# A change to a kernel

A Trainium2 kernel in Tile. Each change is traced through the code before it is run; then its result is given, and at the end why.

## The inputs

From the reference program:

~~~python
kernel_name = 'mk_metaformer_d2_conv_nchw128_67af74'
~~~

The reference program's inputs, by name, type and shape:

~~~text
x: float32 [4, 128, 128, 128]
L0_conv_w_off: float32 [18, 128, 3, 3]
L0_conv_w_conv: float32 [128, 128, 3, 3]
L0_ffn_router_w: float32 [128, 8]
L0_ffn_router_b: float32 [8]
L0_ffn_expert_w: float32 [8, 128, 128]
L0_ffn_expert_b: float32 [8, 128]
L1_conv_alphas: float32 [128, 128]
L1_conv_betas: float32 [128, 128]
L1_ffn_gate_w: float32 [64, 128]
L1_ffn_gate_b: float32 [64]
L1_ffn_weight1: float32 [64, 129, 512]
L1_ffn_weight2: float32 [64, 513, 128]
~~~

## The kernel

This version passes the check below. Parts that the changes do not touch are left out, as marked.

~~~python
from contextlib import ExitStack
import concourse.bass as bass
import concourse.tile as tile
from concourse import mybir
from concourse.masks import make_identity
from concourse._compat import with_exitstack
F32 = mybir.dt.float32
I32 = mybir.dt.int32
U32 = mybir.dt.uint32
AF = mybir.ActivationFunctionType
ALU = mybir.AluOpType
AX = mybir.AxisListType
PSUM = bass.MemoryType.PSUM
DRAM = bass.MemoryType.DRAM
P = 128
NB = 4
NTOK = P * P
E0 = 8
E1 = 64
RUNS = 64
HID = 512
NJ = HID // P
TOPK = 8
KEPT = TOPK // 2
EC = 4
NC = E1 // EC
LATE = NB - 1
TAPS = 9
EPS_C = 1e-6
EPS_T = 1e-5
RB = 8
CB = 16
TW = P + 1
TC = P + 2
OWN = 9
LEFT = (
# ... lines 37 to 43 left out
AHEAD = 7
BANKS = 6
BLOCK = 64
FILL = "fill"
DONE = "done"
class InOrder:
    def __init__(self, tc, engine):
        self.tc, self.engine = tc, engine
    def __getattr__(self, name):
        issue = getattr(self.engine, name)
        def issued(*args, **kwargs):
            return self.tc.keep_in_program_order(issue(*args, **kwargs))
        return issued
class Engines:
    def __init__(self, tc):
        nc = tc.nc
        self.tensor, self.vector = InOrder(tc, nc.tensor), InOrder(tc, nc.vector)
        self.scalar, self.gpsimd = InOrder(tc, nc.scalar), InOrder(tc, nc.gpsimd)
        self.sync = InOrder(tc, nc.sync)
class Turns:
    def __init__(self):
        self.slot = 0
        self.hop = 1
        self.routed = 0
        self.paused = False
        self.jobs = []
        self.filled = {}
    def start(self, job, wait=0, later=False):
        self.jobs.append([job, self.slot + wait, False, later])
    def resume(self, one):
        what = next(one[0], DONE)
        if what is DONE:
            self.jobs.remove(one)
            return False
        one[2] = what is FILL
        one[1] = self.slot + (0 if one[2] else what)
        return True
    def steps(self):
        for one in self.jobs[:]:
            while one[1] <= self.slot and not one[2]:
                if not self.resume(one):
                    break
    def fill(self):
        self.filled[self.slot] = self.filled.get(self.slot, 0) + 1
    def fills(self, spare):
        for one in sorted(self.jobs, key=lambda one: one[3]):
            while one[2]:
                taken = sum(self.filled.get(self.slot - i, 0) for i in range(self.hop))
                if taken + spare >= BANKS or self.filled.get(self.slot, 0) + 2 >= BANKS:
                    return
                self.fill()
                if not self.resume(one):
                    break
def row_groups():
    groups = []
    for g in range(31):
        y, z = 1 + 2 * g, 126 - 2 * g
        groups.append(([y, y + 1, z, z + 1], [3, 2, 1, 0], [(0, y, 2), (2, z, 2)]))
    groups.append(([63, 64, 65, 0], [2, 1, 0, 3], [(0, 63, 3), (3, 0, 1)]))
    return groups
def runs_of(runs, first, step):
    if len({n for _, _, n in runs}) > 1:
        return [(slice(s, s + n), first(y, n)) for s, y, n in runs]
    (_, y, n), (_, z, _) = runs
    ap = first(y, n)
    dims = list(ap.ap)
    return [
        (
            slice(0, 2 * n),
            bass.AP(ap.tensor, ap.offset, [dims[0], [(z - y) * step, 2]] + dims[1:]),
        )
    ]
# ... lines 116 to 132 left out
):
    nc = tc.nc
    out_cm = out.rearrange("b c h w -> b c (h w)")
    const = ctx.enter_context(tc.tile_pool(name="const", bufs=1))
    dram = ctx.enter_context(tc.tile_pool(name="dram", bufs=1, space=DRAM))
    ident = const.tile([P, P], F32, name="ident")
    make_identity(nc, ident)
    eps_c = const.tile([P, 1], F32, name="eps_c")
    nc.vector.memset(eps_c, EPS_C)
    eps_t = const.tile([P, 1], F32, name="eps_t")
    nc.vector.memset(eps_t, EPS_T)
    x2_d = [dram.tile([NTOK, P], F32, name=f"x2_d{b}") for b in range(NB)]
    def x2_cols(b):
        return x2_d[b].rearrange("(x y) c -> x (y c)", y=P)
    best = [const.tile([P, RUNS, TOPK], F32, name=f"best{i}") for i in range(2)]
    best_at = [const.tile([P, RUNS, TOPK], U32, name=f"best_at{i}") for i in range(2)]
    nmax = [const.tile([P, P // 4], F32, name=f"nmax{i}") for i in range(2)]
    esum = [const.tile([P, P // 4], F32, name=f"esum{i}") for i in range(2)]
    iota = const.tile([P, RUNS * TOPK], F32, name="iota")
    token = [const.tile([P, KEPT], F32, name=f"token{b}") for b in range(NB)]
    index = [const.tile([P, KEPT], I32, name=f"index{b}") for b in range(NB)]
    val = [const.tile([P, KEPT], F32, name=f"val{b}") for b in range(NB)]
    with ExitStack() as main:
        wts = main.enter_context(tc.tile_pool(name="wts", bufs=1))
        phase_a, sampling = (main.enter_context(ExitStack()) for _ in range(2))
        pa = phase_a.enter_context(tc.tile_pool(name="pa", bufs=2, side="right"))
        pt = phase_a.enter_context(tc.tile_pool(name="pt", bufs=1, side="right"))
        pb = main.enter_context(tc.tile_pool(name="pb", bufs=2))
        pw = sampling.enter_context(tc.tile_pool(name="pw", bufs=2))
        pg = sampling.enter_context(tc.tile_pool(name="pg", bufs=AHEAD))
        p_x = main.enter_context(tc.tile_pool(name="p_x", bufs=BANKS, space=PSUM))
        p_s = main.enter_context(tc.tile_pool(name="p_s", bufs=1, space=PSUM))
        tabs = main.enter_context(tc.tile_pool(name="tabs", bufs=2, space=DRAM))
        def bank(shape, name):
            return p_x.tile(shape, F32, name=name, tag="bank")
        eng = Engines(tc)
        turns = Turns()
        sums = p_s.tile([P, 4, P], F32, name="sums")
        spread = p_s.tile([P, 2, 4, 4 * TAPS], F32, name="spread")
        class Image:
            def __init__(self, b):
                self.b = b
                self.table = tabs.tile([TW * TC, 2 * P], F32, name=f"table{b}", tag="table")
                self.grid = self.table.rearrange("(i j) e -> i j e", j=TC)
                self.index = pw.tile([P, P, TAPS], I32, name=f"index{b}", tag="index")
                self.weight = {}
                self.xc = {}
                self.z = {}
                self.tails = {}
                self.read = self.normed = self.continued = self.sent = 0
                self.offsets = self.placed = self.known = 0
                self.left = 0
            def load(self, t):
                self.xc[t] = pa.tile([P, RB, P], F32, name="xc", tag="xc")
                eng.sync.dma_start(
                    out=self.xc[t], in_=x[self.b, :, t * RB : (t + 1) * RB, :]
                )
            def border(self):
                eng.sync.dma_start(
                    out=self.grid[0:P, 0 : TC : TC - 1, :],
                    in_=zeros.unsqueeze(1).to_broadcast([P, 2, 2 * P]),
                )
                eng.sync.dma_start(
                    out=self.grid[P:TW, 0 : TC : TC - 1, :],
                    in_=zeros[0:1].unsqueeze(1).to_broadcast([1, 2, 2 * P]),
                )
        first = Image(0)
        first.load(0)
        first.load(1)
        woff_sb = wts.tile([P, 3, P // 2], F32, name="woff_sb")
        nc.vector.memset(woff_sb, 0.0)
        nc.sync.dma_start(out=woff_sb[:, :, 0 : 6 * TAPS], in_=w_off)
        wconv_sb = wts.tile([P, TAPS, P], F32, name="wconv_sb")
        nc.sync.dma_start(out=wconv_sb, in_=w_conv)
        rw_sb = wts.tile([P, E0], F32, name="rw_sb")
        nc.sync.dma_start(out=rw_sb, in_=router_w)
        rb_bc = wts.tile([P, E0], F32, name="rb_bc")
        nc.sync.dma_start(out=rb_bc, in_=router_b.unsqueeze(0).to_broadcast([P, E0]))
        ew_sb = wts.tile([P, E0, P], F32, name="ew_sb")
        nc.sync.dma_start(out=ew_sb, in_=expert_w.rearrange("e d c -> d e c"))
        eb_sb = wts.tile([4 * E0, 4, P], F32, name="eb_sb")
        nc.vector.memset(eb_sb, 0.0)
        for s in range(4):
            nc.sync.dma_start(out=eb_sb[s * E0 : (s + 1) * E0, s, :], in_=expert_b)
        zeros = wts.tile([P, 2 * P], F32, name="zeros")
        nc.vector.memset(zeros, 0.0)
        pads = [wts.tile([P, 4, P + 2], F32, name=f"pad{i}") for i in range(4)]
        for pad in pads:
            nc.vector.memset(pad, 0.0)
        aT_sb = wts.tile([P, P], F32, name="aT_sb")
        nc.sync.dma_start(out=aT_sb, in_=alphas)
        gwT_sb = wts.tile([P, 2 * E1], F32, name="gwT_sb")
        gb_sb = wts.tile([P, 1], F32, name="gb_sb")
        for h in range(2):
            nc.sync.dma_start(out=gwT_sb[:, h * E1 : (h + 1) * E1], in_=gate_w)
            nc.sync.dma_start(out=gb_sb[h * E1 : (h + 1) * E1], in_=gate_b.unsqueeze(1))
        flip = wts.tile([P, P], F32, name="flip")
        nc.gpsimd.memset(flip, 0.0)
# ... lines 231 to 240 left out
        iota_i = pb.tile([P, RUNS * TOPK], I32, name="iota_i", tag="junk", bufs=1)
        nc.gpsimd.iota(iota_i, pattern=[[1, RUNS * TOPK]], base=0, channel_multiplier=0)
        nc.vector.tensor_copy(iota, iota_i)
        by_i = wts.tile([P, CB, 3, 3], I32, name="by_i")
        nc.gpsimd.iota(by_i, pattern=[[1, CB], [1, 3], [0, 3]], base=0, channel_multiplier=0)
        by = wts.tile([P, CB, TAPS], F32, name="by")
        nc.vector.tensor_copy(by, by_i.rearrange("p y a b -> p y (a b)"))
        bx_i = wts.tile([P, 3, 3], I32, name="bx_i")
        nc.gpsimd.iota(bx_i, pattern=[[0, 3], [1, 3]], base=0, channel_multiplier=1)
        bx = wts.tile([P, TAPS], F32, name="bx")
        nc.vector.tensor_copy(bx, bx_i.rearrange("p a b -> p (a b)"))
        e_i = wts.tile([P, E0], I32, name="e_i")
        nc.gpsimd.iota(e_i, pattern=[[1, E0]], base=0, channel_multiplier=0)
        e_f = wts.tile([P, E0], F32, name="e_f")
        nc.vector.tensor_copy(e_f, e_i)
        def stats_tile(pool, n, tag):
            return pool.tile([P, n, 2], F32, name=f"{tag}_mv", tag=f"{tag}_mv")
        def stats(pool, src, mv, tag):
            st = pool.tile([P, 6], F32, name=f"{tag}_st", tag=f"{tag}_st")
            eng.vector.bn_stats(st, src)
            eng.vector.bn_aggr(mv, st)
        def scales(pool, mv, n, eps, tag):
            r = pool.tile([P, n], F32, name=f"{tag}_rs", tag=f"{tag}_rs")
            eng.scalar.activation(r, mv[:, :, 1], AF.Sqrt, bias=eps)
            yield 1
            eng.vector.reciprocal(r, r)
            nb = pool.tile([P, n], F32, name=f"{tag}_nb", tag=f"{tag}_nb")
            eng.vector.scalar_tensor_tensor(nb, mv[:, :, 0], -1.0, r, ALU.mult, ALU.mult)
            return r, nb
        def normalise(src, dst, n, rn):
            r, nb = rn
            for i in range(n):
                eng.scalar.activation(
                    dst(i), src(i), AF.Identity, bias=nb[:, i : i + 1], scale=r[:, i : i + 1]
                )
        def transposes(src, n, by=None):
            tr = bank([P, n, P], "tr")
            for i in range(n):
                if by is None:
                    eng.tensor.transpose(tr[:, i, :], src(i), ident)
                else:
                    eng.tensor.matmul(
                        tr[:, i, :], lhsT=src(i), rhs=by, is_transpose=True, start=True, stop=True
                    )
            return tr
        centre = wts.tile([P, P], F32, name="centre")
        eng.vector.tensor_scalar(centre, ident, -1.0 / P, None, ALU.add)
        for w in [rw_sb] + [ew_sb[:, 4 * h : 4 * h + 4, :] for h in range(2)]:
            pw_c = bank(list(w.shape), "centred")
            eng.tensor.matmul(pw_c, lhsT=centre, rhs=w, start=True, stop=True)
            eng.scalar.copy(w, pw_c)
        def block(im, t):
            while im.continued < t - 1 or im.sent < t - 1 or im.read < 2 * t:
                yield 1
            last = t == P // RB
            ent = pa.tile([P, RB + 1, P], F32, name=f"ent{im.b}_{t}", tag="ent")
            if t == 0:
                eng.vector.memset(ent[:, 0, :], 0.0)
            if last:
                eng.vector.memset(ent[:, 1, :], 0.0)
            else:
                if t == 0 and 0 not in im.xc:
                    im.load(0)
                xc = im.xc.pop(t)
                if (t + 1) * RB < P and t + 1 not in im.xc:
                    im.load(t + 1)
            im.tails[t] = ent[:, RB, :]
            halves, padded = [], []
            def half(h):
# ... lines 310 to 314 left out
                raw = pa.tile([P, 4, P], F32, name="raw", tag="raw")
# ... lines 316 to 333 left out
            def offsets():
# ... lines 335 to 349 left out
                os = pa.tile([P, 4, P], F32, name="os", tag="os", bufs=1)
# ... lines 351 to 363 left out
                if i0 == 0:
                    im.z[q] = pa.tile([P, CB + 2, 6 * TAPS], F32, name=f"z{im.b}_{q}", tag="z")
# ... lines 366 to 405 left out
        def axis_of(pos, which):
            lo = pt.tile([P, CB, TAPS], F32, name=f"lo{which}", tag=f"lo{which}")
            li = pt.tile([P, CB, TAPS], I32, name=f"li{which}", tag="li")
            up = pt.tile([P, CB, TAPS], F32, name=f"up{which}", tag="up")
            w = pt.tile([P, 2, CB, TAPS], F32, name=f"w{which}", tag=f"w{which}")
# ... lines 411 to 422 left out
        def positions(im, q):
# ... lines 424 to 427 left out
            off = pt.tile([P, CB, 2 * TAPS], F32, name="off", tag="off")
# ... lines 429 to 433 left out
            py = pt.tile([P, CB, TAPS], F32, name="py", tag="py")
# ... lines 435 to 437 left out
            px = pt.tile([P, CB, TAPS], F32, name="px", tag="px")
# ... lines 439 to 446 left out
            im.weight[q] = pw.tile(
# ... lines 448 to 457 left out
        def table_of(im, pitch):
            base = turns.slot
            im.left = P // RB + 1 + P // CB
            for t in range(P // RB + 1):
                while turns.slot < base + int(t * pitch):
                    yield 1
                turns.start(block(im, t))
        class Group:
            def __init__(self, im, number, rows, minus, runs):
                self.im, self.b, self.number = im, im.b, number
                self.rows, self.minus, self.runs = rows, minus, runs
            def begin(self):
                self.xg = pb.tile([P, 4, P], F32, name="xg", tag="xg")
                for s, rows in runs_of(
                    self.runs,
                    lambda y, n: x[self.b, :, y : y + n, :].rearrange("c y x -> c (y x)"),
                    P,
                ):
                    eng.sync.dma_start(
                        out=self.xg[:, s, :].rearrange("p s x -> p (s x)"), in_=rows
                    )
            def weights(self, parity):
                self.w = spread[:, parity]
                for s, y, n in self.runs:
                    while n:
                        c = min(n, CB - y % CB)
                        w = self.im.weight[y // CB][:, y % CB : y % CB + c]
                        eng.scalar.copy(
                            self.w[:, s : s + c], w.rearrange("p y k s -> p y (k s)")
                        )
                        s, y, n = s + c, y + c, n - c
            def convolved(self, k0, sT):
                yield 1
                if k0 == 0:
                    eng.tensor.matmul(sums, lhsT=ident, rhs=self.xg, start=True, stop=False)
                for i in range(3):
                    eng.tensor.matmul(
                        sums,
                        lhsT=wconv_sb[:, k0 + i, :],
                        rhs=sT[:, i],
                        start=False,
                        stop=(k0 + i + 1 == TAPS),
                    )
# ... lines 501 to 506 left out
            def __init__(self, group, s):
                self.group, self.s = group, s
                self.y = group.rows[s]
        class Chunk:
            def __init__(self, row, k0):
                self.row, self.k0 = row, k0
                self.shared = k0 > 0
            def gather(self):
                self.g = pg.tile([P, 3, 4, P], F32, name="g", tag="g")
                for i in range(3):
                    k = self.k0 + i
                    eng.gpsimd.indirect_dma_start(
                        out=self.g[:, i].rearrange("p s c -> p (s c)"),
                        out_offset=None,
                        in_=self.row.group.im.table,
                        in_offset=bass.IndirectOffsetOnAxis(
                            ap=self.row.group.im.index[:, self.row.y, k : k + 1], axis=0
                        ),
                    )
            def weighted(self):
                n = 2 if self.shared else 3
                gf = self.g[:, 0:n].rearrange("p k s c -> p (k s) c")
                w = self.row.group.w[:, self.row.s, 4 * self.k0 : 4 * (self.k0 + n)]
                eng.vector.tensor_tensor(
                    gf, gf, w.unsqueeze(2).to_broadcast(list(gf.shape)), ALU.mult
                )
            def weighted_too(self):
                g, y = self.g[:, 2], self.row.y
                w = self.row.group.im.weight[y // CB]
                for v in range(4):
                    eng.scalar.activation(
                        g[:, v, :], g[:, v, :], AF.Copy, scale=w[:, y % CB, self.k0 + 2, v : v + 1]
                    )
            def summed(self):
                self.tr = bank([P, 3, P], "trg")
                for i in range(3):
                    for v in range(4):
                        eng.tensor.matmul(
                            self.tr[:, i, :],
                            lhsT=self.g[:, i, v, :],
                            rhs=ident,
                            is_transpose=True,
                            start=(v == 0),
                            stop=(v == 3),
                        )
            def moved(self):
                group, s = self.row.group, self.row.s
                if s == 0:
                    group.sT = pb.tile([P, 3, 4, P], F32, name="sT", tag="sT")
                eng.scalar.copy(group.sT[:, :, s, :], self.tr)
                if s == 3:
                    turns.start(group.convolved(self.k0, group.sT))
        exps = []
        def mixed(group):
            b, minus, runs = group.b, group.minus, group.runs
            x1T = pb.tile([P, 4, P], F32, name="x1T", tag="x1T", bufs=3)
# ... lines 563 to 567 left out
            x1 = pb.tile([P, 4, P], F32, name="x1", tag="x1", bufs=4)
# ... lines 569 to 577 left out
            for s in range(4):
                eng.tensor.matmul(pl[:, s, :], lhsT=x1T[:, s, :], rhs=rw_sb, start=True, stop=True)
            yield 1
            rs = pb.tile([P, 4], F32, name="b_rs", tag="b_rs")
# ... lines 582 to 585 left out
            lg = pb.tile([P, 4, E0], F32, name="lg", tag="lg")
# ... lines 587 to 589 left out
            m8 = pb.tile([P, 4, E0], F32, name="m8", tag="m8")
            i8 = pb.tile([P, 4, E0], U32, name="i8", tag="i8")
            for s in range(4):
                eng.vector.max(out=m8[:, s, :], in_=lg[:, s, :])
            share = pb.tile([P, 4, 2], F32, name="share", tag="share")
            e2 = pb.tile([P, 4], F32, name="e2", tag="e2")
# ... lines 596 to 602 left out
            ix = pb.tile([P, 4, 2], F32, name="ix", tag="ix")
            eng.vector.tensor_copy(ix, i8[:, :, 0:2])
            yield 1
            eng.vector.tensor_scalar(share[:, :, 0], e2, 1.0, None, ALU.add)
            eng.vector.reciprocal(share[:, :, 0], share[:, :, 0])
            eng.vector.tensor_tensor(share[:, :, 1], e2, share[:, :, 0], ALU.mult)
            oh = pb.tile([P, 4, 2, E0], F32, name="oh", tag="oh")
            eng.vector.tensor_tensor(
# ... lines 611 to 616 left out
            eng.vector.tensor_tensor(
                oh.rearrange("p s j e -> p (s j) e"),
                oh.rearrange("p s j e -> p (s j) e"),
                share.rearrange("p s j -> p (s j)").unsqueeze(2).to_broadcast([P, 8, E0]),
                ALU.mult,
            )
            gate = pb.tile([P, 4, E0], F32, name="gate", tag="gate")
            eng.vector.tensor_tensor(gate, oh[:, :, 0, :], oh[:, :, 1, :], ALU.add)
            scaled = pb.tile([P, 4, E0], F32, name="scaled", tag="scaled")
# ... lines 626 to 631 left out
            gT = pb.tile([4 * E0, P], F32, name="gT", tag="gT")
# ... lines 633 to 635 left out
            def experts():
                for n in range(9):
# ... lines 638 to 640 left out
                    eng.tensor.matmul(
                        pe,
                        lhsT=x1T[:, (n - 1) // 2, :] if n else gT,
                        rhs=ew_sb[:, 4 * h : 4 * h + 4, :] if n else eb_sb,
                        start=True,
                        stop=True,
                    )
                    filled.append((turns.slot + turns.hop, pe))
                    yield 1
            turns.start(experts())
            mv = stats_tile(pb, 4, "c")
            for n in range(9):
                yield 1
                while not filled or filled[0][0] > turns.slot:
                    yield 1
                pe = filled.pop(0)[1]
# ... lines 657 to 674 left out
            xn1 = pb.tile([P, 4, P], F32, name="xn1", tag="xn1", bufs=1)
# ... lines 676 to 680 left out
            xfT = pb.tile([P, 4, P], F32, name="xfT", tag="xfT", bufs=1)
# ... lines 682 to 685 left out
            for s in range(4):
                eng.tensor.matmul(
                    ps[:, s, :], lhsT=xfT[:, minus[s], :], rhs=aT_sb, start=True, stop=True
                )
            yield turns.hop
            x2 = pb.tile([P, 4, P], F32, name="x2", tag="x2", bufs=2)
# ... lines 692 to 699 left out
            for s, rows in runs_of(runs, lambda y, n: x2_cols(b)[:, y * P : (y + n) * P], P):
                eng.sync.dma_start(out=rows, in_=x2[:, s, :].rearrange("p s c -> p (s c)"))
            yield 1
            tn2 = pb.tile([P, 4, P], F32, name="tn2", tag="tn2", bufs=1)
# ... lines 704 to 708 left out
            tn2T = pb.tile([P, 4, P], F32, name="tn2T", tag="tn2T", bufs=1)
# ... lines 710 to 713 left out
            pq = bank([P, 4, P], "pq")
            eng.tensor.matmul(pq, lhsT=gwT_sb, rhs=tn2T, start=True, stop=True)
            yield turns.hop
            if len(exps) > 1:
                exponentials()
            lq = pb.tile([P, 4, P], F32, name="lq", tag="lq")
# ... lines 720 to 728 left out
            g = slice(group.number, group.number + 1)
            low = nmax[p][:, g]
            eng.vector.tensor_tensor(low, tops[0][:, 0:1], tops[1][:, 0:1], ALU.max)
            eng.vector.tensor_scalar(low, low, -1.0, None, ALU.mult)
            last = group.number + 1 == len(groups)
            exps.append((lq, low, esum[p][:, g], b if last else None))
            if turns.routed == NB * len(groups):
                yield 1
                exponentials()
        def exponentials():
            while exps:
                logits, low, total, image = exps.pop(0)
                eng.scalar.activation(logits, logits, AF.Exp, bias=low, accum_out=total)
                if image is not None:
                    turns.start(chosen(image), 1)
                if image == NB - 1:
                    turns.paused = False
        def chosen(b):
            p = b % 2
            small = lambda name, n=KEPT, dtype=F32: pb.tile([P, n], dtype, name=name, tag=name, bufs=1)
            found = best[p].rearrange("p r k -> p (r k)")
            m8, i8 = small("top8", TOPK), small("top8_at", TOPK, U32)
            eng.vector.max(out=m8, in_=found)
            eng.vector.max_index(out=i8, in_max=m8, in_values=found)
            yield 1
            if b + 1 == NB:
                ending.depth += 1 + len(LEFT)
                ending.weights.load(ending.depth - 1)
            place, row, top = small("place"), token[b], small("top")
            for h in range(2):
                half, mine = slice(h * E1, (h + 1) * E1), slice(h * KEPT, (h + 1) * KEPT)
                eng.vector.tensor_copy(place[half], i8[half, mine])
# ... lines 761 to 767 left out
            for k in range(KEPT):
                junk = pb.tile([P, RUNS * TOPK], F32, name="junk", tag="junk", bufs=1)
# ... lines 770 to 780 left out
            def floor_of(n):
                eng.vector.tensor_scalar(over, n[0], n[1], None, ALU.mult)
                eng.vector.tensor_copy(whole, over)
                eng.vector.tensor_copy(run, whole)
                eng.vector.tensor_tensor(over, run, over, ALU.is_gt)
                eng.vector.tensor_tensor(run, run, over, ALU.subtract)
            if b + 1 == NB:
                ending.weights.load(ending.depth)
            floor_of((place, 1.0 / TOPK))
            yield 1
# ... lines 791 to 807 left out
        class Weights:
            def __init__(self, room):
                self.room, self.tiles, self.loaded = room, {}, 0
            def load(self, upto):
                while self.loaded < min(upto, 2 * NC):
                    i = self.loaded
                    layer, c = divmod(i, NC)
                    some = slice(c * EC, (c + 1) * EC)
                    if layer:
                        src = weight2[some, 0:HID, :].rearrange("e (p j) o -> p e (j o)", j=NJ)
                    else:
                        src = weight1[some, 0:P, :].rearrange("e d h -> d e h")
                    rooms = self.room(i)
                    if not isinstance(rooms, list):
                        rooms = [rooms]
                    e = 0
                    self.tiles[i] = []
                    for room in rooms:
                        n = room.shape[1]
                        eng.sync.dma_start(out=room, in_=src[:, e : e + n, :])
                        self.tiles[i] += [room[:, k, :] for k in range(n)]
                        e += n
                    self.loaded += 1
        class Experts:
            def __init__(self, bs, weights, depth, pace):
                self.bs, self.weights, self.depth, self.pace = bs, weights, depth, pace
                m = self.m = len(bs)
                self.given = late.tile([P, E1 * m + 32], F32, name="given", tag="given", bufs=1)
                eng.vector.memset(self.given, 0.0)
                self.units = late.tile([P, NJ, E1 * m + 32], F32, name="units", tag="units", bufs=1)
                eng.vector.memset(self.units[:, :, E1 * m :], 0.0)
                self.outT = late.tile([P, m, 2, E1], F32, name="outT", tag="outT", bufs=1)
                self.streams = depth
                self.tok, self.share, self.done = {}, {}, []
            def lead(self):
                return AHEAD + 2 if turns.hop > 1 else 0
            def start(self):
                turns.start(self.inputs(), later=True)
                turns.start(self.network(), later=True)
            def inputs(self):
                for b in self.bs:
                    yield from self.taken(b)
            def taken(self, b):
                while b not in known:
                    yield 1
                yield self.lead()
                tok = self.tok[b] = late.tile([P, KEPT, P], F32, name=f"tok{b}", tag=f"tok{b % LATE}", bufs=1)
                for k in range(KEPT):
                    eng.gpsimd.indirect_dma_start(
                        out=tok[:, k, :],
                        out_offset=None,
                        in_=x2_d[b],
                        in_offset=bass.IndirectOffsetOnAxis(ap=index[b][:, k : k + 1], axis=0),
                    )
                if self.lead():
                    yield 4
                mv = stats_tile(late, KEPT, "e")
                for k in range(KEPT):
                    stats(late, tok[:, k, :], mv[:, k, :], "e")
                yield 1
                rn = yield from scales(late, mv, KEPT, eps_t, "e")
                yield 1
                tn = late.tile([P, KEPT, P], F32, name="tn", tag="two", bufs=3)
                normalise(lambda k: tok[:, k, :], lambda k: tn[:, k, :], KEPT, rn)
                yield 1
                eng.vector.tensor_tensor(
                    tn, tn, val[b].unsqueeze(2).to_broadcast([P, KEPT, P]), ALU.mult
                )
                sum4 = late.tile([P, P], F32, name="sum4", tag="one")
# ... lines 877 to 890 left out
                share = self.share[b] = late.tile(
                    [P, KEPT, P], F32, name=f"share{b}", tag=f"share{b % LATE}", bufs=1
                )
                for k in range(KEPT):
                    wide = late.tile([P, P], F32, name="wide", tag="one")
# ... lines 896 to 901 left out
                    same = late.tile([P, P, KEPT], F32, name="same", tag="two", bufs=3)
# ... lines 903 to 910 left out
                    )
                    eng.vector.tensor_reduce(share[:, k, :], same, AX.X, ALU.add)
            def network(self):
                m, weights, done = self.m, self.weights, self.done
                while not pooled.issuperset(self.bs):
                    yield 1
                def first_layer(c):
                    while c not in weights.tiles:
                        yield 1
                    yield FILL
                    ph = bank([P, HID], "ph")
                    w1 = weights.tiles.pop(c)
                    for e in range(EC):
                        at = m * (c * EC + e)
                        eng.tensor.matmul(
                            ph[32 * e : 32 * e + 32, :],
                            lhsT=self.given[:, at : at + 32],
                            rhs=w1[e],
                            start=True,
                            stop=True,
                        )
                    yield turns.hop
                    weights.load(c + 1 + self.depth)
                    hidden = late.tile([P, HID], F32, name="hidden", tag="two", bufs=3)
                    eng.scalar.copy(hidden, ph)
# ... lines 936 to 952 left out
                    )
                    done.append(c)
                def second_layer(c):
                    while NC + c + 1 not in weights.tiles:
                        yield 1
                    yield FILL
                    po = bank([P, 2, P], "po2")
                    for i in range(2):
                        w2 = weights.tiles.pop(NC + c + i)
                        for j in range(NJ):
                            for e in range(EC):
# ... lines 964 to 971 left out
                    yield turns.hop
                    weights.load(NC + c + 2 + self.depth)
                    outs = late.tile([P, 2, P], F32, name="outs", tag="two", bufs=3)
                    eng.scalar.copy(outs, po)
# ... lines 976 to 984 left out
                    for h in range(2):
# ... lines 986 to 990 left out
                        )
                    done.append(c)
                for c in range(NC):
                    turns.start(first_layer(c), later=True)
                    yield self.pace
                while len(done) < NC:
                    yield 1
                some = self.units[:, :, 0 : E1 * m]
                eng.scalar.activation(some, some, AF.Gelu)
                yield 1
                for c in range(0, NC, 2):
                    turns.start(second_layer(c), later=True)
                    yield 2 * self.pace
                while len(done) < NC + NC // 2:
                    yield 1
                for b in self.bs:
                    turns.start(self.give(b), later=True)
                    yield self.pace
                while len(done) < NC + NC // 2 + m:
                    yield 1
                tiles = [(b, t) for b in self.bs for t in range(P // RB)]
                for i in range(self.streams):
                    turns.start(self.sent(tiles[i :: self.streams]), later=True)
            def give(self, b):
                tok, share = self.tok[b], self.share[b]
                yield FILL
                px = bank([P, P], "px")
# ... lines 1018 to 1021 left out
                outs = late.tile([P, P], F32, name="outs", tag="one")
# ... lines 1023 to 1026 left out
                for k in range(KEPT):
                    eng.tensor.matmul(
                        four[:, k, :], lhsT=share[:, k, :], rhs=outs, start=True, stop=True
                    )
                yield turns.hop
                eng.vector.tensor_tensor(tok, tok, four, ALU.add)
                yield self.lead()
                for k in range(KEPT):
                    if k and self.lead():
                        yield 1
                    eng.gpsimd.indirect_dma_start(
                        out=x2_d[b],
                        out_offset=bass.IndirectOffsetOnAxis(ap=index[b][:, k : k + 1], axis=0),
                        in_=tok[:, k, :],
                        in_offset=None,
                    )
                if self.lead():
                    yield 3
                self.done.append(b)
            def sent(self, tiles):
                def load(b, t):
                    xt = self.part()
                    eng.sync.dma_start(
                        out=xt.rearrange("p i c -> p (i c)"),
                        in_=x2_cols(b)[:, t * RB * P : (t + 1) * RB * P],
                    )
                    return xt
                def turned(g, xt, ob, filled, done):
                    yield FILL
                    pf = bank([P, HID], "pf")
                    for i in range(4):
                        some = slice(i * P, (i + 1) * P)
                        eng.tensor.transpose(pf[:, some], xt[:, g, some], ident)
                    filled.append(g)
                    yield turns.hop
                    if g == 0:
                        eng.scalar.copy(ob[:, g, :], pf)
                    else:
                        eng.vector.tensor_copy(ob[:, g, :], pf)
                    done.append(g)
                ahead = None
                for n, (b, t) in enumerate(tiles):
                    while turns.paused:
                        yield 1
                    if ahead is None:
                        ahead = load(b, t)
                        if self.lead():
                            yield 2
                    xt, ob, filled, done = ahead, self.part(), [], []
                    for g in range(2):
                        turns.start(turned(g, xt, ob, filled, done), later=True)
                    while len(filled) < 2:
                        yield 1
                    ahead = None
                    if n + 1 < len(tiles) and not turns.paused:
                        ahead = load(*tiles[n + 1])
                    while len(done) < 2:
                        yield 1
                    if self.lead():
                        yield 1
                    (eng.sync if self.lead() else eng.scalar).dma_start(
                        out=out_cm[b, :, t * RB * P : (t + 1) * RB * P],
                        in_=ob.rearrange("p i x -> p (i x)"),
                    )
        class Ending(Experts):
            def network(self):
                weights, done = self.weights, self.done
                (b,) = self.bs
                alone = [late.tile([P, NC // 2, EC, 32], F32, name="w", tag="w", bufs=4) for _ in range(2)]
                for z in alone:
                    eng.vector.memset(z, 0.0)
                while b not in pooled:
                    yield 1
                for i, z in enumerate(alone):
                    h = NC // 2
                    flat = z.rearrange("p c e z -> p (c e z)")
                    column = flat[:, i * h : i * h + 1]
                    column = bass.AP(
                        column.tensor, column.offset, [column.ap[0], [EC * 32 + 1, h], [32, EC]]
                    )
                    eng.vector.tensor_copy(
                        column,
                        self.given[:, i * h * EC : (i + 1) * h * EC].rearrange(
                            "p (c e) -> p c e", e=EC
# ... lines 1111 to 1113 left out
                for c in range(NC):
                    w1 = weights.tiles.pop(c)
                    for e in range(EC):
                        eng.tensor.matmul(
# ... lines 1118 to 1122 left out
                        )
                    weights.load(c + 1 + self.depth)
                    yield 1
                hidden = late.tile([P, HID], F32, name="hidden", tag="two", bufs=3)
# ... lines 1127 to 1145 left out
                def outputs(c):
                    po = bank([P, 4, P], "po2")
                    for i in range(4):
                        while NC + c + i not in weights.tiles:
                            yield 1
                        w2 = weights.tiles.pop(NC + c + i)
                        for j in range(NJ):
                            for e in range(EC):
# ... lines 1154 to 1160 left out
                                )
                        weights.load(NC + c + i + 1 + self.depth)
                    yield 1
                    outs = late.tile([P, 4, P], F32, name="outs", tag="two", bufs=3)
# ... lines 1165 to 1174 left out
                    for h in range(2):
# ... lines 1176 to 1180 left out
                        )
                    done.append(c)
                for c in range(0, NC, 4):
                    turns.start(outputs(c), later=True)
                    yield 1
                while len(done) < 4:
                    yield 1
                turns.start(self.give(b), later=True)
                while len(done) < 5:
                    yield 1
                tiles = [(b, t) for t in range(P // RB)]
                for i in range(self.streams):
                    turns.start(self.sent(tiles[i :: self.streams]), later=True)
        groups = row_groups()
        slots = len(groups) * 12
        total = NB * slots
        images = {0: first}
        first.border()
        turns.start(table_of(first, pitch=5))
        while turns.jobs:
            turns.steps()
            turns.fills(0)
            turns.slot += 1
        def biases():
            for whole, bias, to, n in (
                (HID, weight1[:, P, :], b1T, NJ),
                (P, weight2[:, HID, :], b2T.unsqueeze(1), 1),
            ):
                rows = late.tile([E1, whole], F32, name="rows", tag="two", bufs=3)
                eng.sync.dma_start(out=rows, in_=bias)
                yield 3
                yield FILL
                pbt = bank([P, n, E1], "pbt")
                for j in range(n):
                    eng.tensor.transpose(
                        pbt[:, j, :],
                        rows.rearrange("e (p j) -> e j p", j=n)[:, j, :],
                        ident[:E1, :E1],
                    )
                yield turns.hop
                eng.vector.tensor_copy(to, pbt)
        def in_turn():
            for b in range(NB):
                for number, (rows_of, minus, runs) in enumerate(groups):
                    if b in images and images[b].left:
                        raise ValueError("a table is late")
                    group = Group(images[b], number, rows_of, minus, runs)
# ... lines 1228 to 1236 left out
        turns.hop = 2
        start = turns.slot + 2
        chunk[0].row.group.weights(0)
        n = -1
        while n < total + 3 or turns.jobs:
            turns.slot = start + n
            b, k = divmod(n, slots)
            if k == 0 and b + 1 < NB:
                images[b + 1] = Image(b + 1)
                images[b + 1].border()
                pitch = (slots - AHEAD - BLOCK) / (P // RB)
                turns.start(table_of(images[b + 1], pitch))
            if n + 1 < total:
                chunk[n + 1].weighted()
            if 0 <= n - 2 < total:
                chunk[n - 2].moved()
            turns.steps()
            if n >= 0 and n + 3 < total and (n + 3) % 12 == 0:
                chunk[n + 3].row.group.weights((n + 3) // 12 % 2)
            if n + 1 < total and chunk[n + 1].shared:
                chunk[n + 1].weighted_too()
            if 0 <= n < total:
                chunk[n].summed()
                turns.fill()
            turns.fills(0)
            if n == LATE * slots:
                phase_a.close()
                late = main.enter_context(tc.tile_pool(name="late", bufs=2, side="right"))
                b1T = late.tile([P, NJ, E1], F32, name="b1T", tag="b1T", bufs=1)
                b2T = late.tile([P, E1], F32, name="b2T", tag="b2T", bufs=1)
                turns.start(biases(), later=True)
                part = lambda: late.tile([P, 2, HID], F32, name="w", tag="w", bufs=4)
                middle = Experts(range(LATE), Weights(lambda i: [part(), part()]), 2, 2)
                middle.part = part
                middle.weights.load(2)
                middle.start()
            if 0 <= n - 2 < total:
                chunk[n - 2] = None
            if 0 <= n and len(chunk) < total:
                chunk.append(next(source))
            n += 1
            if n == total - 6:
                turns.paused = True
            if n == total + 2:
                turns.hop = 1
                sampling.close()
                own = main.enter_context(tc.tile_pool(name="own", bufs=OWN))
                flat = lambda w: w[:, 0:8, :].rearrange("p (n q) c -> p n (q c)", q=4)
                others = [
                    [pad.rearrange("p y x -> p (y x)")[:, 0:HID].unsqueeze(1) for pad in pads],
                    [(late, f"{tile}{b}") for tile in ("tok", "share") for b in (1, 2)],
                    [flat(wconv_sb), flat(ew_sb)],
                ]
                def room(i):
                    i %= OWN + 3 + len(LEFT)
                    if i < OWN:
                        return own.tile([P, EC, HID], F32, name="w", tag="w")
                    i -= OWN
                    if i == 1:
                        return [
                            pool.tile([P, 1, HID], F32, name="w", tag=tag, bufs=1)
                            for pool, tag in others[1]
                        ]
                    if i < 3:
                        return others[i]
                    return [
                        pb.tile([P, n, HID], F32, name="w", tag=tag, bufs=bufs)
                        for tag, n, bufs in LEFT[i - 3]
                    ]
                ending = Ending(range(LATE, NB), Weights(room), OWN + 2, 1)
                ending.part = lambda: own.tile([P, 2, HID], F32, name="w", tag="w")
                ending.streams = OWN // 2
                ending.weights.load(OWN + 2)
                ending.start()
def kernel(**inputs):
    import numpy as np
    import concourse.bacc as bacc
    from concourse.bass_utils import run_bass_kernel_spmd
    w_off = inputs["L0_conv_w_off"].transpose(1, 3, 2, 0).reshape(P, 3, 6 * TAPS)
    w_conv = inputs["L0_conv_w_conv"].transpose(1, 2, 3, 0).reshape(P, TAPS, P)
    given = {
        "x": inputs["x"],
        "w_off": w_off,
        "w_conv": w_conv,
        "router_w": inputs["L0_ffn_router_w"],
        "router_b": inputs["L0_ffn_router_b"],
        "expert_w": inputs["L0_ffn_expert_w"],
        "expert_b": inputs["L0_ffn_expert_b"],
        "alphas": inputs["L1_conv_alphas"].T,
        "gate_w": inputs["L1_ffn_gate_w"].T,
        "gate_b": inputs["L1_ffn_gate_b"],
        "weight1": inputs["L1_ffn_weight1"],
        "weight2": inputs["L1_ffn_weight2"],
    }
    nc = bacc.Bacc("TRN2", target_bir_lowering=False, num_devices=1)
    arrays, args = {}, []
    for name, a in given.items():
        a = np.ascontiguousarray(a)
        arrays[f"in_{name}"] = a
        args.append(
            nc.dram_tensor(
                f"in_{name}", a.shape, mybir.dt.from_np(a.dtype), kind="ExternalInput"
            ).ap()
        )
    args.append(nc.dram_tensor("out_0", (NB, P, P, P), F32, kind="ExternalOutput").ap())
    with tile.TileContext(nc) as tc:
        metaformer_kernel(tc, *args)
    r = run_bass_kernel_spmd(nc, [arrays], core_ids=[0])
    return r.results[0]["out_0"]
~~~

## The check

Each version is built for the chip and then run in the instruction-level simulator with its race detector on. The run must end, and the outputs must be finite and agree with the reference within bounds. A version can fail by a data race, a semaphore race, a deadlock, NaN or inf, wrong values, a read of memory that it has not written, or a refusal by the build. The simulator fills memory that was never written with NaN and refuses most reads of bytes that still belong to an earlier tile. Tile gives a tile its slot at its first write; tiles of one tag take their slots in the order in which the code first writes them, while other ready work may be reordered; a deadlock over slots is found when the kernel is built. The race detector takes semaphore waits and drains, with what follows from them, as order. Queue order serves between TensorE's matmuls and transposes, except in the row-tile case below; on another engine it does not order a compute instruction's write after an earlier compute instruction's read, whatever the distance. It also counts as data races, when nothing orders them, two engines on one PSUM bank and 32-partition quadrant, reads included; two matmuls from different row tiles of one tiling mode into one bank and quadrant; and two Pool instructions in which different Q7 cores both read or both write the same 16 partitions, the cores being counted from each operand's start partition. A wait on an engine's compute instruction covers its earlier compute instructions. Most reads of SBUF or PSUM bytes last written under another tensor's name are refused, padding included.

## Change 1, to the kernel above

~~~diff
--- before.py
+++ after.py
@@ -65,7 +65,6 @@
         self.slot = 0
         self.hop = 1
         self.routed = 0
-        self.paused = False
         self.jobs = []
         self.filled = {}
     def start(self, job, wait=0, later=False):
@@ -741,8 +740,6 @@
                 eng.scalar.activation(logits, logits, AF.Exp, bias=low, accum_out=total)
                 if image is not None:
                     turns.start(chosen(image), 1)
-                if image == NB - 1:
-                    turns.paused = False
         def chosen(b):
             p = b % 2
             small = lambda name, n=KEPT, dtype=F32: pb.tile([P, n], dtype, name=name, tag=name, bufs=1)
@@ -838,7 +835,8 @@
                 eng.vector.memset(self.units[:, :, E1 * m :], 0.0)
                 self.outT = late.tile([P, m, 2, E1], F32, name="outT", tag="outT", bufs=1)
                 self.streams = depth
-                self.tok, self.share, self.done = {}, {}, []
+                self.among = True
+                self.tok, self.share, self.done, self.gone = {}, {}, [], []
             def lead(self):
                 return AHEAD + 2 if turns.hop > 1 else 0
             def start(self):
@@ -1059,18 +1057,16 @@
                         eng.tensor.transpose(pf[:, some], xt[:, g, some], ident)
                     filled.append(g)
                     yield turns.hop
-                    if g == 0:
+                    if g == 0 or self.among and turns.hop == 1:
                         eng.scalar.copy(ob[:, g, :], pf)
                     else:
                         eng.vector.tensor_copy(ob[:, g, :], pf)
                     done.append(g)
                 ahead = None
                 for n, (b, t) in enumerate(tiles):
-                    while turns.paused:
-                        yield 1
                     if ahead is None:
                         ahead = load(b, t)
-                        if self.lead():
+                        if self.among:
                             yield 2
                     xt, ob, filled, done = ahead, self.part(), [], []
                     for g in range(2):
@@ -1078,20 +1074,25 @@
                     while len(filled) < 2:
                         yield 1
                     ahead = None
-                    if n + 1 < len(tiles) and not turns.paused:
+                    if n + 1 < len(tiles):
                         ahead = load(*tiles[n + 1])
+                        if self.among and turns.hop == 1:
+                            yield 2
                     while len(done) < 2:
                         yield 1
-                    if self.lead():
+                    if self.among:
                         yield 1
-                    (eng.sync if self.lead() else eng.scalar).dma_start(
+                    (eng.sync if self.among else eng.scalar).dma_start(
                         out=out_cm[b, :, t * RB * P : (t + 1) * RB * P],
                         in_=ob.rearrange("p i x -> p (i x)"),
                     )
+                self.gone.append(len(tiles))
         class Ending(Experts):
             def network(self):
                 weights, done = self.weights, self.done
                 (b,) = self.bs
+                while len(middle.gone) < middle.streams:
+                    yield 1
                 alone = [late.tile([P, NC // 2, EC, 32], F32, name="w", tag="w", bufs=4) for _ in range(2)]
                 for z in alone:
                     eng.vector.memset(z, 0.0)
@@ -1201,6 +1202,10 @@
             turns.steps()
             turns.fills(0)
             turns.slot += 1
+        def ahead():
+            for i in range(OWN + 2):
+                ending.weights.load(i + 1)
+                yield 3
         def biases():
             for whole, bias, to, n in (
                 (HID, weight1[:, P, :], b1T, NJ),
@@ -1275,8 +1280,6 @@
             if 0 <= n and len(chunk) < total:
                 chunk.append(next(source))
             n += 1
-            if n == total - 6:
-                turns.paused = True
             if n == total + 2:
                 turns.hop = 1
                 sampling.close()
@@ -1306,7 +1309,8 @@
                 ending = Ending(range(LATE, NB), Weights(room), OWN + 2, 1)
                 ending.part = lambda: own.tile([P, 2, HID], F32, name="w", tag="w")
                 ending.streams = OWN // 2
-                ending.weights.load(OWN + 2)
+                ending.among = False
+                turns.start(ahead())
                 ending.start()
 def kernel(**inputs):
     import numpy as np
~~~

### Trace

1. The hunks in order.
 - `Turns.paused` goes, with its clearing in `exponentials` and its setting at `n == total - 6`.
 - `Experts` gains `among = True` and the list `gone`.
 - `turned`: with `among` and hop 1, both halves of `ob` are copied from PSUM by ScalarE.
 - `sent`: the pause loop goes. The waits test `among`. A wait of 2 slots follows the prefetch at hop 1. The output DMA of `middle` is always on `eng.sync`. `gone` is appended at the end.
 - `Ending.network` waits for `len(middle.gone) < middle.streams` before it takes `alone` (pool `late`, tag "w", 4 buffers).
 - The new job `ahead` spreads eleven weight loads, one every 3 slots, and replaces `load(OWN + 2)`. `ending.among = False`.
 No shape, pool or buffer count changes.

2. Names. `ahead` in `sent` is assigned there, so it is local and does not reach the new function. The new `ahead()` reads `ending`, bound before `turns.start(ahead())`; its body first runs in the next `turns.steps()`. `middle` is bound at `n == LATE * slots`, with slots = 32 * 12 = 384, so at n = 1152. `Ending.network` runs after total + 2 = 1538. No printed line still reads `turns.paused`. Closed for the printed lines.

3. Can the wait on `middle.gone` last for ever? `middle` has depth 2, so `streams` is 2. Its tiles number 3 * 16 = 48, 24 for each stream. Each `sent` ends with `self.gone.append(len(tiles))`, giving length 2. The streams need only `turned`, banks and "w" slots. None of these needs `Ending.network`. The `gone` of `ending` is another list. The main loop runs while `turns.jobs` is not empty. The wait ends.

4. Slots of tag "w" in `late`. Before the change `alone` took two of the four while `middle` was still sending. Now the two streams have all four to themselves.
 - First trip at hop 1: A loads xtA0, B loads xtB0. Once `filled` has two entries, all eight transposes that read xtA0 are issued, then xtA1 is loaded. Its slot is free or comes from xtA0.
 - Then the ScalarE copies write obA0. Live at most: xtA1, obA0, one xt and one ob of B, which is four.
 - Middle trip: does the load of xtB1 on sync stand in front of an output DMA that must free its slot? At that write obA0 may be unsent, xtA1 is live, and xtB0 is released by its transposes. Three others at most are in the way, so no.
 - obA1 is first written after the DMA of obA0 was issued, since `self.part()` of the next trip follows that DMA.
 - Last trip: no prefetch. `gone` grows after the final DMA, and the memsets of `alone` come later in the code, so their slots are freed by DMAs already issued.
 No cycle here.

5. Sync queue. Output DMAs of `middle` now share it with the weight loads. Could a load at the head wait for something behind it?
 - Rooms 0 to 8 are `own`, nine buffers over the closed `sampling` memory. The last gathers, `summed`, `moved` and `weights` come from chunks up to 1535, issued by n = 1537, before the close.
 - Room 9 is `pads`, used in the table phase.
 - Room 10 is tags tok1, tok2, share1, share2. If `middle` is in its sending phase, the waits on `done` show its `give` jobs were issued. The load now comes 30 slots later than before, so the readers are at least as far along.
 None needs a later sync DMA.

6. Is a weight popped before `ahead` has loaded it? `Ending.network` pops `weights.tiles.pop(c)` with no wait. It first waits for `b not in pooled`. Where `pooled` is filled is left out. Printed lines of `chosen` for the last image raise `depth` and call `load(ending.depth - 1)`, that is load(11 + len(LEFT)). This covers tiles 0 to 10 whether `ahead` is finished or not. `load` counts with `self.loaded`, so room order stays 0, 1, 2, and later calls of `ahead` with a smaller bound do nothing. In the loop `load(c + 1 + self.depth)` keeps ahead of c. Closed, assuming that `pooled` for image 3 needs its known tokens, which `taken` waits for with `while b not in known`.

7. Do loads from `chosen` overwrite `wconv_sb`, `ew_sb` or LEFT tags too early? The bounds and place of these calls are unchanged, and they come after the last `exponentials`.

8. PSUM banks at the change of hop. Streams no longer stop at 1530. At slot n = 1537 (hop 2) up to four fills may be made; those that then yield `turns.hop` resume at 1539. At n = 1538 (hop 1) `taken` counts only that slot, so up to four more. Eight requests can meet six banks. Is that a deadlock? The seventh write waits for the copy of one of the six banks, and that copy needs only matmuls already issued. It locks only if a copy of the seventh bank precedes, on the same engine, the copy that it waits for. `fills` sorts `later` jobs last, so the last fills of slot 1538, the seventh and eighth in all, would likely be `turned`. These stand near the end of `turns.jobs`, behind running `mixed` jobs. At 1539 `steps` resumes the jobs in the order of `turns.jobs`.

9. Step 8 needs an addition: banks of `experts` carry `turns.slot + turns.hop` and `mixed` pops one per slot, so after the change of hop one bank per group is held a slot longer than counted. The late reader is again a `mixed` job that stands before the short-lived `turned` jobs. The `mixed` of the last group, the only one appended late, reaches its experts only at hop 1. The excess delays TensorE without turning the order round. Parts of `mixed` are left out, so no exact bank count can be formed; no printed line gives a reversal.

10. Operands. `eng.scalar.copy(ob[:, g, :], pf)` reads PSUM fp32 and writes SBUF, which the Trainium skill's PSUM page allows for ScalarE. The same engine already copies g = 0. A sync DMA from SBUF to DRAM in fp32 has no cast. Values are the same copies.

11. DRAM. Continued streams read `x2_d[0..2]` while the last groups write `x2_d[3]`; other tensors. The scatters of `give` for images 0 to 2 are issued before `sent` starts, and the reads of `x2_d[b]` after them are tracked. Output ranges are disjoint per (b, t). The ending writes only image 3.

12. Weighing. The schedule moves, but the new waits all end, and the "w" slots are under less pressure. The riskiest new access is the `middle` traffic across the change of hop, with banks and sync queue shared. It is closed by the fill order in `sorted(self.jobs, ...)` and by transposes being issued before `ahead = load(...)`. For `alone`, `while len(middle.gone) < middle.streams` closes it. The remaining doubt is a slot cycle through the bank count of step 8. The forecast is a pass.

Verdict before the run: it passes the check (chance of passing: 82 in 100).

### Result

The version passed the check. It also gave the right result on a Trainium2 chip.

## Why change 1 passed

A near version deadlocked:

~~~text
DeadlockException: Deadlock detected!
Tile w_77977 (needed by I-77978, InstDMACopy from kernel.py::55) is waiting for a slot of tag 'w' (without tag= or offset=, a tile's tag is its name) of pool 'late' (bufs=4); all of that tag's slots are held by w_77817, w_77891, w_77956, w_77957.
Tile pf_78057 (needed by I-78058, InstMatmult from kernel.py::55) is waiting for a slot of tag 'bank' of pool 'p_x' (bufs=6); all of that tag's slots are held by pe_78026, pe_78055, pf_77967, pf_77972, pf_78028, pq_78019.
If the tiles on a line above must be live at the same time, raise bufs= for their tag or give some of them another tag.
  line 1343, in kernel: with tile.TileContext(nc) as tc:
~~~

From that version to this one:

~~~diff
--- before.py
+++ after.py
@@ -837,5 +837,5 @@
                 self.streams = depth
                 self.among = True
-                self.tok, self.share, self.done = {}, {}, []
+                self.tok, self.share, self.done, self.gone = {}, {}, [], []
             def lead(self):
                 return AHEAD + 2 if turns.hop > 1 else 0
@@ -1087,8 +1087,11 @@
                         in_=ob.rearrange("p i x -> p (i x)"),
                     )
+                self.gone.append(len(tiles))
         class Ending(Experts):
             def network(self):
                 weights, done = self.weights, self.done
                 (b,) = self.bs
+                while len(middle.gone) < middle.streams:
+                    yield 1
                 alone = [late.tile([P, NC // 2, EC, 32], F32, name="w", tag="w", bufs=4) for _ in range(2)]
                 for z in alone:
~~~

The easiest break is the four-slot tag "w" of pool `late`. The two `middle` streams take their `xt` and `ob` tiles from it, and `Ending.network` takes the two `alone` tiles there. The near version lacks only the `gone` list and its wait, so `alone` was memset, and so got slots, while `middle` was still sending. `alone` is released only in the course of the first layer, which stands behind `while b not in pooled`, thus behind the last groups' routing.

The message shows the cycle. The DMA load of w_77977 waits for "w". The consecutive w_77956 and w_77957 are likely `alone`, leaving two slots for two streams. Likely the `ob` tile or tiles that pf_77967 and pf_77972 are copied into could then not be written either, so their banks stayed held. With pe, pq and another pf in the other four, pf_78057 found no bank, and the routing that `alone` waits for could not go on.

`while len(middle.gone) < middle.streams` stands before the first write of `alone`. Each stream appends only after its last output DMA is in the code, and none of them needs `Ending.network`. The streams therefore keep all four slots. Slots given at first write, in code order within a tag, is the checker's stated rule.

The trace in hindsight. The forecast was right. Step 4, with step 3, decided it: `alone` stays off tag "w" until both streams have ended. Step 8 is false in "that copy needs only matmuls already issued" and in "It locks only if a copy of the seventh bank precedes": the near version's message joins a bank wait to a wait for tag "w", so a bank can also be held because its copy lacks a destination slot. Steps 8 and 9 also guess at the order of `mixed` jobs, since the end of `in_turn`, three lines at the head of the loop in `experts` and other parts of `mixed` are left out. Step 6 rests on where `pooled` is filled, also left out. The result settles the doubt of step 12 for this build: no slot cycle was found, and the chip's result was right.

To carry over. When streams are allowed to run on into a later phase in Tile, check which later tiles share their tag and are first written before a long wait. A memset placed ahead of that wait holds the slots through it, and PSUM banks whose copies need those slots can close the cycle.
